# A change to a kernel

A Trainium2 kernel in raw Bass. Each change is traced through the code before it is run; then its result is given, and at the end why.

## The inputs

From the reference program:

~~~python
kernel_name = 'mk_conv_attn_hybrid_d2_conv_nchw128_12ba79'
~~~

The reference program's inputs, by name, type and shape:

~~~text
x: float32 [4, 128, 64, 64]
L0_conv_norm_w: float32 [128]
L0_conv_norm_b: float32 [128]
L0_conv_Wq: float32 [128, 128]
L0_conv_bq: float32 [128]
L0_conv_Wk: float32 [128, 128]
L0_conv_bk: float32 [128]
L0_conv_Wv: float32 [128, 128]
L0_conv_bv: float32 [128]
L0_conv_Wo: float32 [128, 128]
L0_conv_bo: float32 [128]
L1_attn_Wq: float32 [128, 128]
L1_attn_bq: float32 [128]
L1_attn_Wk: float32 [128, 128]
L1_attn_bk: float32 [128]
L1_attn_Wv: float32 [128, 128]
L1_attn_bv: float32 [128]
L1_ffn_router_w: float32 [128, 8]
L1_ffn_router_b: float32 [8]
L1_ffn_expert_w: float32 [8, 128, 128]
L1_ffn_expert_b: float32 [8, 128]
~~~

## The kernel

This version passes the check below. Parts that the changes do not touch are left out, as marked.

~~~python
import concourse.bass as bass
from concourse import mybir
from contextlib import ExitStack
def conv_attn_hybrid_kernel(nc, x, norm_w, norm_b, wq, bq, wk, bk, wv, bv_rows, wo, bo,
                            l1_wqT, l1_bq, l1_wkvT, l1_bkv_rows, router_w, router_b_rows,
                            expert_w, expert_b3, c_ident, c_center, c_mean, c_group, c_sel, c_lower,
                c_edges, out):
    fp32, bf16, fp16, i32 = mybir.dt.float32, mybir.dt.bfloat16, mybir.dt.float16, mybir.dt.int32
    ALU = mybir.AluOpType
    ACT = mybir.ActivationFunctionType
    AX = mybir.AxisListType
    B, C, N = x.shape
    P = 128
    T = 512
    NCH = N // T
    KT = N // P
    NP = KT // 2
    E = router_w.shape[1]
    GPARTS = 3
    NB = N // 256
    GN_EPS = LN_EPS = 1e-5
    TOP = 16384.0
    RSQRT_SEED = float(0x5F3759DF)
    RSQRT_STEPS = 12
    LAG = 3
    PREP_STEPS = 27
    H_STEP = 21
    GATE_STEPS = 15
    ctx = ExitStack()
    with ctx:
        def sb(name, shape, dt=fp32):
            return ctx.enter_context(nc.sbuf_tensor(name, shape, dt))
        def pb(name, shape):
            return ctx.enter_context(nc.psum_tensor(name, shape, fp32))
        def sem(name):
            return ctx.enter_context(nc.semaphore(name))
        ident = sb("ident", [P, P])
# ... lines 38 to 40 left out
        group = sb("group", [P, P])
        ones = sb("ones", [P, P])
# ... lines 43 to 45 left out
        wq_s, wk_s, wv_s, wo_s = (sb(n, [P, P]) for n in ("wq_s", "wk_s", "wv_s", "wo_s"))
        wq1_s = sb("wq1_s", [P, P])
        wkv1_s = sb("wkv1_s", [P, 2 * P])
        cols = sb("cols", [P, 6])
        gw_c, gb_c, bq_c, bk_c, bo_c, bq1_c = (cols[:, i:i + 1] for i in range(6))
        bv_s = sb("bv_s", [P, P])
# ... lines 52 to 56 left out
        xs = sb("xs", [P, N])
        qh, ql, kh, kl = (sb(n, [P, N], fp16) for n in ("qh", "ql", "kh", "kl"))
        vs = sb("vs", [P, KT, P])
        st = sb("st", [P, NP, 2 * T])
        self32 = st[0:E * GPARTS, NP - 1, 0:E * P]
        temps = st[:, :, :].rearrange("p a n -> p (a n)")
        h = temps[:, 0:N]
        qf, kf = temps[:, N:2 * N], temps[:, 2 * N:3 * N]
        qkf = temps[:, N:3 * N].rearrange("p (a n) -> p a n", a=2)
        bstats = sb("bstats", [P, NCH, 6])
        chst = sb("chst", [P, 2])
        gst = sb("gst", [P, 2])
        gsm = sb("gsm", [P, 8])
        amx = sb("amx", [P, 2, NCH])
        am2 = sb("am2", [P, 2])
        amr = sb("amr", [2, 1])
        amd = sb("amd", [2, 2])
        ag = sb("ag", [P, 2])
        iv = sb("iv", [P, 2])
        sc = sb("sc", [P, 1])
        acc = sb("acc", [P, 2, T])
        mx = acc[:, 0, :]
# ... lines 79 to 106 left out
        SB = 3
        psS = pb("psS", [P, SB, T])
        psM = pb("psM", [P, T])
        psO = pb("psO", [P, T])
        ps0 = pb("ps0", [P, T])
        ps1 = pb("ps1", [P, T])
        ps2 = pb("ps2", [P, T])
        consts_loaded, consts_made, x_loaded = sem("consts_loaded"), sem("consts_made"), sem("x_loaded")
        prep_step, group_summed, h_read = sem("prep_step"), sem("group_summed"), sem("h_read")
        q_made, kv_made = sem("q_made"), sem("kv_made")
        q_stored, kv_held, absmax_taken, absmax_turned = (
            sem(n) for n in ("q_stored", "kv_held", "absmax_taken", "absmax_turned"))
        absmax_shared, high_parts, low_parts = sem("absmax_shared"), sem("high_parts"), sem("low_parts")
        scores_ready, scores_copied, max_taken, shifted = (
            sem(n) for n in ("scores_ready", "scores_copied", "max_taken", "shifted"))
        probs_ready, pv_done, rows_added = sem("probs_ready"), sem("pv_done"), sem("rows_added")
# ... lines 123 to 126 left out
        heads_copied, heads_normed, heads_mixed, layer0_out = (
            sem(n) for n in ("heads_copied", "heads_normed", "heads_mixed", "layer0_out"))
# ... lines 129 to 136 left out
        gates_turned, gates_stored, gate_spread, gated, expert_done, result_ready, stored = (
            sem(n) for n in ("gates_turned", "gates_stored", "gate_spread", "gated", "expert_done",
                             "result_ready", "stored"))
        block = ctx.enter_context(nc.Block())
        n_const = [0]
        def walk(eng, prepare, first_scores, chunk, side):
            def image(b, n0, first):
                prepare(b, n0)
                first_scores(b, n0)
                if first:
                    for c in range(NCH - 2):
                        chunk(b, c, c, c % 2, 2)
                else:
                    chunk(b, 0, n0, 0, 2)
                    chunk(b, 1, n0 + 1, 1, 2)
                    with eng.Fori(1, NCH // 2 - 1) as twos:
                        c = twos * 2
                        chunk(b, c, n0 + c, 0, 2)
                        chunk(b, c + 1, n0 + c + 1, 1, 2)
                chunk(b, NCH - 2, n0 + NCH - 2, 0, 1)
                chunk(b, NCH - 1, n0 + NCH - 1, 1, 0)
            image(0, 0, True)
            with eng.Fori(1, B) as b:
                image(b, b * NCH, False)
            for n in range(B * NCH, B * NCH + LAG):
                for j in range(NP):
                    side(n, n % NCH, n % 2, j)
        def has(n, lag):
            return not isinstance(n, int) or lag <= n < B * NCH + lag
        def tile_in_image(c, back):
            return (c - back) % NCH if isinstance(c, int) else c - back
        @block.sync
        def _(sp):
            def const(dst, src):
                sp.dma_start(dst, src).then_inc(consts_loaded, 16)
                n_const[0] += 16
            for i, v in enumerate((norm_w, norm_b, bq, bk, bo, l1_bq)):
                const(cols[:, i:i + 1], v)
            for dst, src in ((group, c_group), (wq_s, wq), (wk_s, wk), (wv_s, wv), (bv_s, bv_rows)):
                const(dst[:, :], src)
            def load_x(b):
                sp.dma_start(xs[:, :], x[bass.ds(b, 1), :, :].rearrange("a c n -> (a c) n")).then_inc(x_loaded, 16)
            def store(m, b, j):
                sp.wait_ge(result_ready, m + 1)
                sp.dma_start(out[bass.ds(b, 1), :, j * T:(j + 1) * T].rearrange("a c n -> (a c) n"),
                             ob[:, :]).then_inc(stored, 16)
            load_x(0)
            for dst, src in ((ident, c_ident), (center, c_center), (wo_s, wo), (lower, c_lower), (wq1_s, l1_wqT),
                             (wkv1_s, l1_wkvT), (bkv1_s, l1_bkv_rows), (rw_s, router_w), (rb_s, router_b_rows),
                             (eb_s, expert_b3), (meancol, c_mean)):
                const(dst[:, :], src)
            const(self32, c_sel)
            const(edges[:, :, :].rearrange("p a n -> p (a n)"), c_edges)
            const(ew_s[:, :, :], expert_w.rearrange("e d c -> d e c"))
            for m in range(NCH - LAG):
                store(m, 0, m)
            with sp.Fori(1, B) as b:
                sp.wait_ge(layer0_out, b * NCH)
                load_x(b)
                for m in range(NCH - LAG, NCH):
                    store((b - 1) * NCH + m, b - 1, m)
                for m in range(NCH - LAG):
                    store(b * NCH + m, b, m)
            for m in range(NCH - LAG, NCH):
                store((B - 1) * NCH + m, B - 1, m)
            sp.wait_ge(stored, 16 * B * NCH)
        CONSTS = n_const[0]
        @block.gpsimd
        def _(pool):
            nc.gpsimd.memset(ones[:, :], 1.0).then_inc(consts_made, 1)
            def ln_diagonal(k, m):
                pool.wait_ge(rsqrt_step[k], RSQRT_STEPS * m + RSQRT_STEPS)
                if not (isinstance(m, int) and m == 0):
                    pool.wait_ge(ln_spread[k], m)
                nc.gpsimd.tensor_tensor(dgn[:, :, :], ident[:, :].unsqueeze(1).to_broadcast([P, 4, P]),
                                        rsm[k][:, 3, :].unsqueeze(2).to_broadcast([P, 4, P]),
                                        ALU.mult).then_inc(ln_diag[k], 1)
# ... lines 214 to 226 left out
            def mask_edges(m):
                pool.wait_ge(l1_kv_stored, 2 * m + 2)
                for s in (0, 1):
                    last = nc.gpsimd.tensor_tensor(v3[:, :, 2 * s, :], v3[:, :, 1, :],
                                                   edges[:, s, :].unsqueeze(2).to_broadcast([P, 4, P]), ALU.mult)
                last.then_inc(edges_masked, 1)
            def side(n, c, par, j):
                if j == 3 and has(n, 1):
                    ln_diagonal(0, n - 1)
                if j == 8 and has(n, 1):
                    mask_edges(n - 1)
                if j == 15 and has(n, 2):
                    ln_diagonal(1, n - 2)
            def chunk(b, c, n, par, ahead):
                for j in range(NP):
                    if j:
                        add_rows(n, j)
                    side(n, c, par, j)
                fold_rows(n)
            pool.wait_ge(consts_loaded, CONSTS)
            walk(pool, lambda b, n0: None, lambda b, n0: None, chunk, side)
        @block.scalar
        def _(act):
            act.wait_ge(consts_loaded, CONSTS)
            nc.scalar.activation(sel[:, :, :].rearrange("p a n -> p (a n)"), self32, ACT.Copy).then_inc(consts_made, 1)
            nc.scalar.activation(identb[:, :], ident[:, :], ACT.Copy).then_inc(consts_made, 1)
            def prepare(b, n0):
                for t in range(NCH):
                    act.wait_ge(q_made, NCH * b + t + 1)
                    nc.scalar.activation(qf[:, t * T:(t + 1) * T], psS[:, t % 2, :], ACT.Identity,
                                         bias=bq_c).then_inc(q_stored, 1)
                act.wait_ge(prep_step, PREP_STEPS * b + PREP_STEPS)
                for dst, src, s in ((kh, kf, 1), (qh, qf, 0)):
                    nc.scalar.activation(dst[:, :], src, ACT.Copy, scale=iv[:, s:s + 1]).then_inc(high_parts, 1)
            def copy_scores(n, k, first):
                act.wait_ge(scores_ready, KT * n + k + 1)
                if not first:
                    act.wait_ge(pv_done, NP * (n - 1) + k // 2 + 1)
                    act.wait_ge(rows_added, NP * (n - 1) + max(k // 2, 1))
                nc.scalar.activation(st[:, k // 2, (k % 2) * T:(k % 2 + 1) * T], psS[:, k % SB, :],
                                     ACT.Copy).then_inc(scores_copied, 1)
            def exponentiate(n, j):
                act.wait_ge(shifted, NP * n + j + 1)
                nc.scalar.activation(st[:, j, :], st[:, j, :], ACT.Exp, scale=sc[:, :]).then_inc(probs_ready, 1)
            def first_scores(b, n0):
                act.wait_ge(low_parts, 2 * b + 2)
                for k in range(KT):
                    copy_scores(n0, k, True)
            def ln_center(k, m):
                act.wait_ge(centered[k], m + 1)
                nc.scalar.activation(xc[:, :], ps0[:, :], ACT.Copy).then_inc(center_copied[k], 1)
                act.wait_ge(center_copied[k], m + 1)
                nc.scalar.activation(sq[:, :], xc[:, :], ACT.Square).then_inc(squared[k], 1)
            def l1_query(m, par):
                act.wait_ge(l1_q_made, m + 1)
                nc.scalar.activation(q1[:, par, :], ps0[:, :], ACT.Identity, bias=bq1_c).then_inc(l1_q_stored, 1)
            def scale_window(m, j, tiles_added):
                act.wait_ge(window_added, 4 * tiles_added)
# ... lines 285 to 295 left out
            def copy_heads(n):
                act.wait_ge(pv_done, NP * n + NP)
                nc.scalar.activation(osb[:, :], psO[:, :], ACT.Copy).then_inc(heads_copied, 1)
            def side(n, c, par, j):
                if has(n, 1):
                    if j == 1:
                        ln_center(0, n - 1)
                    if j == 5:
                        l1_query(n - 1, 1 - par)
                if has(n, 2):
                    if j == 11:
                        scale_window(n - 2, tile_in_image(c, 2), min(n, B * NCH) if isinstance(n, int) else n)
                    if j == 13:
                        ln_center(1, n - 2)
                if has(n, 3):
                    if j == 1:
                        exp_logits(n - 3)
                    if j == 3:
                        store_gates(n - 3)
            def chunk(b, c, n, par, ahead):
                for j in range(3):
                    exponentiate(n, j)
                for j in range(NP):
                    if ahead:
                        copy_scores(n + 1, 2 * j, False)
                        copy_scores(n + 1, 2 * j + 1, False)
                    side(n, c, par, j)
                    if j + 3 < NP:
                        exponentiate(n, j + 3)
                copy_heads(n)
            walk(act, prepare, first_scores, chunk, side)
        @block.vector
        def _(dve):
            v = nc.vector
            dve.wait_ge(consts_loaded, CONSTS)
            def rsqrt(var, s, step, base, k0):
                def link(ins):
                    ins.then_inc(step, 1)
                    link.k += 1
                    dve.wait_ge(step, base + link.k)
                link.k = k0
                link(v.tensor_scalar(s[1].bitcast(i32), s[0].bitcast(i32), 1, None, ALU.logical_shift_right))
# ... lines 338 to 340 left out
                    link(v.scalar_tensor_tensor(s[2], s[1], -0.5, s[0], ALU.mult, ALU.mult))
                    link(v.scalar_tensor_tensor(s[3], s[2], 1.5, s[3], ALU.add, ALU.mult))
                return link.k
            def prepare(b, n0):
                base = PREP_STEPS * b
                k = 0
                def link(ins):
                    nonlocal k
                    ins.then_inc(prep_step, 1)
                    k += 1
                    dve.wait_ge(prep_step, base + k)
                dve.wait_ge(x_loaded, 16 * b + 16)
                for t in range(NCH):
                    last = v.bn_stats(bstats[:, t, :], xs[:, t * T:(t + 1) * T])
                if not isinstance(b, int):
                    dve.wait_ge(window_scaled, n0 - 2)
                link(last)
                v.memset(mst[:, 0:2 * P], 0.0).then_inc(prep_step, 1)
                k += 1
                link(v.bn_aggr(chst[:, :], bstats[:, :, :].rearrange("p a n -> p (a n)")))
                link(v.scalar_tensor_tensor(chst[:, 1:2], chst[:, 0:1], chst[:, 0:1], chst[:, 1:2], ALU.mult, ALU.add))
                dve.wait_ge(group_summed, b + 1)
                link(v.tensor_copy(gst[:, :], ps0[:, 0:2]))
                s = [gsm[:, i:i + 1] for i in range(8)]
                link(v.scalar_tensor_tensor(s[4], gst[:, 0:1], gst[:, 0:1], gst[:, 1:2], ALU.mult, ALU.subtract))
                link(v.tensor_scalar(s[0], s[4], -1.0, GN_EPS, ALU.mult, ALU.add))
                k = rsqrt(None, s, prep_step, base, k)
                link(v.tensor_tensor(s[5], s[3], gw_c, ALU.mult))
                link(v.scalar_tensor_tensor(s[6], gst[:, 0:1], s[5], gb_c, ALU.mult, ALU.subtract))
                if not isinstance(b, int):
                    dve.wait_ge(pv_done, NP * n0)
                    dve.wait_ge(rows_added, NP * n0)
                link(v.tensor_scalar(h, xs[:, :], s[5], s[6], ALU.mult, ALU.subtract))
                for t in range(NCH):
                    i = NCH * b + t
                    tile = slice(t * T, (t + 1) * T)
                    dve.wait_ge(kv_made, i + 1)
                    v.tensor_scalar(kf[:, tile], (psS[:, 2, :], psM[:, :])[t % 2], bk_c, None, ALU.add).then_inc(kv_held, 1)
                    v.tensor_tensor(vs[:, 4 * t:4 * t + 4, :], (ps0, ps1)[t % 2][:, :].rearrange("p (a n) -> p a n", a=4),
                                    bv_s[:, :].unsqueeze(1).to_broadcast([P, 4, P]), ALU.add).then_inc(kv_held, 1)
                    dve.wait_ge(q_stored, i + 1)
                    dve.wait_ge(kv_held, 2 * i + 2)
                    last = v.tensor_reduce(amx[:, :, t:t + 1], qkf[:, :, tile], AX.X, ALU.max,
                                           apply_absolute_value=True)
                link(last)
                v.tensor_reduce(am2[:, :].unsqueeze(2), amx[:, :, :], AX.X, ALU.max).then_inc(absmax_taken, 1)
                dve.wait_ge(absmax_turned, b + 1)
                link(v.tensor_reduce(amr[:, :], ps0[0:2, 0:P], AX.X, ALU.max))
                v.tensor_scalar(amd[:, :], ident[0:2, 0:2], amr[:, :], None, ALU.mult).then_inc(prep_step, 1)
                k += 1
                dve.wait_ge(absmax_shared, b + 1)
                link(v.tensor_scalar(ag[:, :], ps0[:, 0:2], 1e-30, None, ALU.max))
                v.tensor_scalar(sc[:, :], ag[:, 0:1], ag[:, 1:2], float(C) ** -0.5 / TOP ** 2, ALU.mult, ALU.mult)
                link(v.reciprocal(iv[:, :], ag[:, :]))
                v.tensor_scalar(iv[:, :], iv[:, :], TOP, None, ALU.mult).then_inc(prep_step, 1)
                k += 1
                assert k == PREP_STEPS, k
                dve.wait_ge(prep_step, base + PREP_STEPS)
                for i, (lo, hi, src, s) in enumerate(((kl, kh, kf, 1), (ql, qh, qf, 0))):
                    dve.wait_ge(high_parts, 2 * b + i + 1)
                    v.scalar_tensor_tensor(lo[:, :], src, iv[:, s:s + 1], hi[:, :], ALU.mult,
                                           ALU.subtract).then_inc(low_parts, 1)
            def take_max(n, k):
                dve.wait_ge(scores_copied, KT * n + k + 1)
                half = acc[:, k % 2, :]
                if k < 2:
                    v.tensor_copy(half, psS[:, k % SB, :]).then_inc(max_taken, 1)
                else:
                    dve.wait_ge(max_taken, KT * n + k - 1)
                    v.tensor_tensor(half, psS[:, k % SB, :], half, ALU.max).then_inc(max_taken, 1)
            def fold_max(n):
                dve.wait_ge(max_taken, KT * n + KT)
# ... lines 413 to 416 left out
            def query_maxima(n):
                dve.wait_ge(max_turned, n + 1)
                v.tensor_reduce(mq[:, :].unsqueeze(2), ps1[:, :].rearrange("p (a n) -> p a n", a=4), AX.X,
                                ALU.max).then_inc(query_max, 1)
                dve.wait_ge(query_max, n + 1)
                if not (isinstance(n, int) and n == 0):
                    dve.wait_ge(max_spread, n)
                diagonal(dgm, mq[:, :]).then_inc(max_diag, 1)
# ... lines 425 to 435 left out
            def residual(c, n, par):
                dve.wait_ge(heads_mixed, n + 1)
                v.scalar_tensor_tensor(tt[:, par, :], ps1[:, :], bo_c, xs[:, bass.ds(c * T, T)], ALU.add,
                                       ALU.add).then_inc(layer0_out, 1)
            def shift(n, j):
                if j == 0:
                    dve.wait_ge(max_spread, n + 1)
                pair = st[:, j, :].rearrange("p (a n) -> p a n", a=2)
                v.tensor_tensor(pair, pair, psM[:, :].unsqueeze(1).to_broadcast([P, 2, T]),
                                ALU.subtract).then_inc(shifted, 1)
            def first_scores(b, n0):
                for k in range(KT):
                    take_max(n0, k)
                fold_max(n0)
                query_maxima(n0)
# ... lines 451 to 481 left out
                def link(ins):
                    ins.then_inc(gate_step, 1)
                    link.k += 1
                    dve.wait_ge(gate_step, GATE_STEPS * m + link.k)
# ... lines 486 to 518 left out
            def gate_input(m, e):
                dve.wait_ge(gate_spread, E * m + e + 1)
                if e >= 2:
                    dve.wait_ge(expert_done, E * m + e - 1)
                v.tensor_tensor(zg[:, e % 2, :], ps2[:, :], z[:, :], ALU.mult).then_inc(gated, 1)
# ... lines 524 to 528 left out
            def side(n, c, par, j):
                if has(n, 1):
                    if j == 2:
                        ln_rsqrt(0, n - 1)
                    if j == 4:
                        ln_scale(0, n - 1, y)
                    if j in (6, 7):
                        l1_keys_values(n - 1, j - 6)
                    if j in (9, 10):
                        add_windows(n - 1, tile_in_image(c, 1), j - 9)
                if has(n, 3):
                    if j == 0:
                        ln_scale(1, n - 3, z)
                    if j == 1:
                        gate_logits(n - 3)
                    if j == 2:
                        gate_weights(n - 3)
                    if 4 <= j < 4 + E:
                        gate_input(n - 3, j - 4)
                    if j == 12:
                        result(n - 3)
                if has(n, 2):
                    if j == 12:
                        l1_residual(n - 2, par)
                    if j == 14:
                        ln_rsqrt(1, n - 2)
            def chunk(b, c, n, par, ahead):
                for j in range(4):
                    shift(n, j)
                    if j == 2 and not (isinstance(c, int) and c == 0):
                        residual(c - 1, n - 1, 1 - par)
                for j in range(NP):
                    if ahead:
                        take_max(n + 1, 2 * j)
                        take_max(n + 1, 2 * j + 1)
                    side(n, c, par, j)
                    if j + 4 < NP:
                        shift(n, j + 4)
                if ahead:
                    fold_max(n + 1)
                invert_sums(n)
                if ahead:
                    query_maxima(n + 1)
                norm_heads(n)
                if not ahead:
                    residual(c, n, par)
            walk(dve, prepare, first_scores, chunk, side)
        @block.tensor
        def _(pe):
            mm = nc.tensor.matmul
            pe.wait_ge(consts_loaded, CONSTS)
            pe.wait_ge(consts_made, 3)
            def prepare(b, n0):
                pe.wait_ge(prep_step, PREP_STEPS * b + 4)
                mm(ps0[:, 0:2], group[:, :], chst[:, :], start=True, stop=True).then_inc(group_summed, 1)
                pe.wait_ge(prep_step, PREP_STEPS * b + H_STEP)
                for t in range(NCH):
                    i = NCH * b + t
                    tile = slice(t * T, (t + 1) * T)
                    if t >= 2:
                        pe.wait_ge(q_stored, i - 1)
                        pe.wait_ge(kv_held, 2 * i - 2)
                    mm(psS[:, t % 2, :], wq_s[:, :], h[:, tile], start=True, stop=True).then_inc(q_made, 1)
                    mm((psS[:, 2, :], psM[:, :])[t % 2], wk_s[:, :], h[:, tile], start=True, stop=True)
                    for u in range(4):
                        last = mm((ps0, ps1)[t % 2][:, u * P:(u + 1) * P], h[:, t * T + u * P:t * T + (u + 1) * P],
                                  wv_s[:, :], start=True, stop=True)
                    last.then_inc(kv_made, 1)
                pe.wait_ge(absmax_taken, b + 1)
                mm(ps0[0:2, 0:P], am2[:, :], ident[:, :], start=True, stop=True).then_inc(absmax_turned, 1)
                pe.wait_ge(prep_step, PREP_STEPS * b + PREP_STEPS - 3)
                mm(ps0[:, 0:2], ones[0:2, :], amd[:, :], start=True, stop=True).then_inc(absmax_shared, 1)
            def scores(n, c, k, after_image=False):
                if k >= SB:
                    pe.wait_ge(max_taken, KT * n + k - SB + 1)
                elif not after_image:
                    pe.wait_ge(max_taken, KT * (n - 1) + KT - (KT - 1 - k) % SB)
                qs = bass.ds(c * T, T)
                key = slice(k * P, (k + 1) * P)
                dst = psS[:, k % SB, :]
                mm(dst, kh[:, key], qh[:, qs], start=True, stop=False)
                mm(dst, kh[:, key], ql[:, qs], start=False, stop=False)
                mm(dst, kl[:, key], qh[:, qs], start=False, stop=True).then_inc(scores_ready, 1)
# ... lines 612 to 619 left out
            def turn_max(n):
                pe.wait_ge(max_folded, n + 1)
                for u in range(4):
                    last = nc.tensor.transpose(ps1[:, u * P:(u + 1) * P], mx[:, u * P:(u + 1) * P], ident[:, :])
                last.then_inc(max_turned, 1)
# ... lines 625 to 628 left out
            def sum_rows(n):
                pe.wait_ge(rows_added, NP * n + NP)
                for u in range(4):
                    last = mm(ps2[:, u:u + 1], rs[:, u * P:(u + 1) * P], ones[:, 0:1], start=True, stop=True)
                last.then_inc(sums_ready, 1)
            def spread_sums(n):
                pe.wait_ge(sums_diag, n + 1)
                mm(ps2[:, :], ones[:, :], dgl[:, :, :].rearrange("p a n -> p (a n)"), start=True,
                   stop=True).then_inc(sums_spread, 1)
            def mix_heads(n):
                pe.wait_ge(heads_normed, n + 1)
                mm(ps1[:, :], wo_s[:, :], osb[:, :], start=True, stop=True).then_inc(heads_mixed, 1)
            def first_scores(b, n0):
                pe.wait_ge(low_parts, 2 * b + 2)
                for k in range(KT):
                    scores(n0, 0, k, True)
                turn_max(n0)
                for k in range(SB):
                    scores(n0 + 1, 1, k)
                spread_max(n0)
            def ln_center(k, m, src, ready):
                pe.wait_ge(ready, m + 1)
                if k == 0 and not (isinstance(m, int) and m < 2):
                    pe.wait_ge(normed[1], m - 1)
                mm(ps0[:, :], center[:, :], src, start=True, stop=True).then_inc(centered[k], 1)
# ... lines 654 to 702 left out
            def spread_gate(m, e):
                if e:
                    pe.wait_ge(gated, E * m + e)
                mm(ps2[:, :], sel[:, e, :], gT[:, :], start=True, stop=True).then_inc(gate_spread, 1)
            def expert(m, e):
                pe.wait_ge(gated, E * m + e + 1)
                mm(ps1[:, :], ew_s[:, e, :], zg[:, e % 2, :], start=False, stop=(e == E - 1)).then_inc(expert_done, 1)
            def side(n, c, par, j):
                if has(n, 3):
                    if j == 0:
                        ln_spread_rsqrt(1, n - 3)
                    if j == 1:
                        router(n - 3)
                    if j == 3:
                        turn_gates(n - 3)
                    if j == 4:
                        expert_bias(n - 3)
                        spread_gate(n - 3, 0)
                    if 4 < j < 4 + E:
                        spread_gate(n - 3, j - 4)
                        expert(n - 3, j - 5)
                    if j == 4 + E:
                        expert(n - 3, E - 1)
                if has(n, 1):
                    if j == 1:
# ... lines 728 to 736 left out
                    if j in (9, 10):
                        l1_block(n - 1, j - 9)
                if has(n, 2):
                    if j == 12:
                        l1_attend(n - 2, par)
                    if j == 13:
                        ln_center(1, n - 2, t1[:, :], t1_ready)
                    if j == 14:
                        ln_variance(1, n - 2)
            def chunk(b, c, n, par, ahead):
                for j in range(NP):
                    values(n, j)
                    if ahead:
                        for k in (2 * j, 2 * j + 1):
                            if k >= SB:
                                scores(n + 1, c + 1, k)
                    side(n, c, par, j)
                if has(n, 3):
                    pe.wait_ge(result_ready, n - 2)
                sum_rows(n)
                if ahead:
                    turn_max(n + 1)
                if ahead == 2:
                    for k in range(SB):
                        scores(n + 2, c + 2, k)
                if ahead:
                    spread_max(n + 1)
                spread_sums(n)
                mix_heads(n)
            walk(pe, prepare, first_scores, chunk, side)
def kernel(**inputs):
    import numpy as np
# ... lines 769 to 780 left out
    group = np.zeros((c, c), f)
# ... lines 782 to 795 left out
    arrays = {
# ... lines 797 to 807 left out
        "expert_b3": np.ascontiguousarray(np.tile(arr("L1_ffn_expert_b"), (3, 1))),
# ... lines 809 to 813 left out
    args = [nc.dram_tensor(n, a.shape, mybir.dt.float32, kind="ExternalInput").ap() for n, a in arrays.items()]
    args.append(nc.dram_tensor("out", (b, c, hh * ww), mybir.dt.float32, kind="ExternalOutput").ap())
# ... lines 816 to 819 left out
~~~

## The check

Each version is built for the chip and then run in the instruction-level simulator with its race detector on. The run must end, and the outputs must be finite and agree with the reference within bounds. A version can fail by a data race, a semaphore race, a deadlock, NaN or inf, wrong values, a read of memory that it has not written, or a refusal by the build. The simulator fills memory that was never written with NaN and refuses most reads of bytes that still belong to an earlier tile.

## Change 1, to the kernel above

~~~diff
--- before.py
+++ after.py
@@ -14,17 +14,19 @@
     T = 512
     NCH = N // T
     KT = N // P
+    GROUP_CH = 4
     NP = KT // 2
     E = router_w.shape[1]
     GPARTS = 3
     NB = N // 256
     GN_EPS = LN_EPS = 1e-5
-    TOP = 16384.0
+    XHAT_MAX = float(GROUP_CH * N) ** 0.5
+    TOP = 32768.0
     RSQRT_SEED = float(0x5F3759DF)
     RSQRT_STEPS = 12
     LAG = 3
-    PREP_STEPS = 27
-    H_STEP = 21
+    SETUP_STEPS = 13
+    PREP_STEPS = 20
     GATE_STEPS = 15
     ctx = ExitStack()
     with ctx:
@@ -61,18 +63,19 @@
         self32 = st[0:E * GPARTS, NP - 1, 0:E * P]
         temps = st[:, :, :].rearrange("p a n -> p (a n)")
         h = temps[:, 0:N]
-        qf, kf = temps[:, N:2 * N], temps[:, 2 * N:3 * N]
-        qkf = temps[:, N:3 * N].rearrange("p (a n) -> p a n", a=2)
+        wabs = temps[:, N:N + 2 * P].rearrange("p (a n) -> p a n", a=2)
         bstats = sb("bstats", [P, NCH, 6])
         chst = sb("chst", [P, 2])
         gst = sb("gst", [P, 2])
         gsm = sb("gsm", [P, 8])
-        amx = sb("amx", [P, 2, NCH])
-        am2 = sb("am2", [P, 2])
+        cabs = sb("cabs", [P, 4])
+        most = sb("most", [P, 1])
+        bound = sb("bound", [P, 2])
         amr = sb("amr", [2, 1])
         amd = sb("amd", [2, 2])
         ag = sb("ag", [P, 2])
-        iv = sb("iv", [P, 2])
+        pw = sb("pw", [P, 2])
+        ipw = sb("ipw", [P, 2])
         sc = sb("sc", [P, 1])
         acc = sb("acc", [P, 2, T])
         mx = acc[:, 0, :]
@@ -112,11 +115,11 @@
         ps1 = pb("ps1", [P, T])
         ps2 = pb("ps2", [P, T])
         consts_loaded, consts_made, x_loaded = sem("consts_loaded"), sem("consts_made"), sem("x_loaded")
-        prep_step, group_summed, h_read = sem("prep_step"), sem("group_summed"), sem("h_read")
-        q_made, kv_made = sem("q_made"), sem("kv_made")
-        q_stored, kv_held, absmax_taken, absmax_turned = (
-            sem(n) for n in ("q_stored", "kv_held", "absmax_taken", "absmax_turned"))
-        absmax_shared, high_parts, low_parts = sem("absmax_shared"), sem("high_parts"), sem("low_parts")
+        setup_step, abs_made, bounds_made, bounds_turned, bounds_shared = (
+            sem(n) for n in ("setup_step", "abs_made", "bounds_made", "bounds_turned", "bounds_shared"))
+        prep_step, group_summed, h_ready = sem("prep_step"), sem("group_summed"), sem("h_ready")
+        q_made, k_made, v_made = sem("q_made"), sem("k_made"), sem("v_made")
+        high_parts, low_parts, v_stored = sem("high_parts"), sem("low_parts"), sem("v_stored")
         scores_ready, scores_copied, max_taken, shifted = (
             sem(n) for n in ("scores_ready", "scores_copied", "max_taken", "shifted"))
         probs_ready, pv_done, rows_added = sem("probs_ready"), sem("pv_done"), sem("rows_added")
@@ -159,7 +162,7 @@
             with eng.Fori(1, B) as b:
                 image(b, b * NCH, False)
             for n in range(B * NCH, B * NCH + LAG):
-                for j in range(NP):
+                for j in range(NP + 1):
                     side(n, n % NCH, n % 2, j)
         def has(n, lag):
             return not isinstance(n, int) or lag <= n < B * NCH + lag
@@ -174,13 +177,18 @@
                 const(cols[:, i:i + 1], v)
             for dst, src in ((group, c_group), (wq_s, wq), (wk_s, wk), (wv_s, wv), (bv_s, bv_rows)):
                 const(dst[:, :], src)
-            def load_x(b):
-                sp.dma_start(xs[:, :], x[bass.ds(b, 1), :, :].rearrange("a c n -> (a c) n")).then_inc(x_loaded, 16)
+            def load_x(b, t):
+                tile = slice(t * T, (t + 1) * T)
+                sp.dma_start(xs[:, tile], x[bass.ds(b, 1), :, tile].rearrange("a c n -> (a c) n")).then_inc(x_loaded, 16)
+            def next_x(b, t):
+                sp.wait_ge(layer0_out, b * NCH + t + 1)
+                load_x(b + 1, t)
             def store(m, b, j):
                 sp.wait_ge(result_ready, m + 1)
                 sp.dma_start(out[bass.ds(b, 1), :, j * T:(j + 1) * T].rearrange("a c n -> (a c) n"),
                              ob[:, :]).then_inc(stored, 16)
-            load_x(0)
+            for t in range(NCH):
+                load_x(0, t)
             for dst, src in ((ident, c_ident), (center, c_center), (wo_s, wo), (lower, c_lower), (wq1_s, l1_wqT),
                              (wkv1_s, l1_wkvT), (bkv1_s, l1_bkv_rows), (rw_s, router_w), (rb_s, router_b_rows),
                              (eb_s, expert_b3), (meancol, c_mean)):
@@ -188,17 +196,17 @@
             const(self32, c_sel)
             const(edges[:, :, :].rearrange("p a n -> p (a n)"), c_edges)
             const(ew_s[:, :, :], expert_w.rearrange("e d c -> d e c"))
-            for m in range(NCH - LAG):
-                store(m, 0, m)
-            with sp.Fori(1, B) as b:
-                sp.wait_ge(layer0_out, b * NCH)
-                load_x(b)
-                for m in range(NCH - LAG, NCH):
-                    store((b - 1) * NCH + m, b - 1, m)
-                for m in range(NCH - LAG):
-                    store(b * NCH + m, b, m)
-            for m in range(NCH - LAG, NCH):
-                store((B - 1) * NCH + m, B - 1, m)
+            for t in range(NCH):
+                next_x(0, t)
+                if t >= LAG - 1:
+                    store(t - LAG + 1, 0, t - LAG + 1)
+            with sp.Fori(1, B - 1) as b:
+                for t in range(NCH):
+                    next_x(b, t)
+                    m = t - LAG + 1
+                    store(b * NCH + m, b if m >= 0 else b - 1, m % NCH)
+            for m in range((B - 1) * NCH - LAG + 1, B * NCH):
+                store(m, m // NCH, m % NCH)
             sp.wait_ge(stored, 16 * B * NCH)
         CONSTS = n_const[0]
         @block.gpsimd
@@ -235,7 +243,7 @@
                     ln_diagonal(0, n - 1)
                 if j == 8 and has(n, 1):
                     mask_edges(n - 1)
-                if j == 15 and has(n, 2):
+                if j == NP and has(n, 2):
                     ln_diagonal(1, n - 2)
             def chunk(b, c, n, par, ahead):
                 for j in range(NP):
@@ -243,6 +251,7 @@
                         add_rows(n, j)
                     side(n, c, par, j)
                 fold_rows(n)
+                side(n, c, par, NP)
             pool.wait_ge(consts_loaded, CONSTS)
             walk(pool, lambda b, n0: None, lambda b, n0: None, chunk, side)
         @block.scalar
@@ -250,14 +259,20 @@
             act.wait_ge(consts_loaded, CONSTS)
             nc.scalar.activation(sel[:, :, :].rearrange("p a n -> p (a n)"), self32, ACT.Copy).then_inc(consts_made, 1)
             nc.scalar.activation(identb[:, :], ident[:, :], ACT.Copy).then_inc(consts_made, 1)
+            nc.scalar.activation(wabs[:, 0, :], wq_s[:, :], ACT.Abs).then_inc(abs_made, 1)
+            nc.scalar.activation(wabs[:, 1, :], wk_s[:, :], ACT.Abs).then_inc(abs_made, 1)
+            nc.scalar.activation(cabs[:, :], cols[:, 0:4], ACT.Abs).then_inc(abs_made, 1)
+            act.wait_ge(setup_step, SETUP_STEPS)
             def prepare(b, n0):
                 for t in range(NCH):
-                    act.wait_ge(q_made, NCH * b + t + 1)
-                    nc.scalar.activation(qf[:, t * T:(t + 1) * T], psS[:, t % 2, :], ACT.Identity,
-                                         bias=bq_c).then_inc(q_stored, 1)
-                act.wait_ge(prep_step, PREP_STEPS * b + PREP_STEPS)
-                for dst, src, s in ((kh, kf, 1), (qh, qf, 0)):
-                    nc.scalar.activation(dst[:, :], src, ACT.Copy, scale=iv[:, s:s + 1]).then_inc(high_parts, 1)
+                    i = NCH * b + t
+                    tile = slice(t * T, (t + 1) * T)
+                    act.wait_ge(k_made, i + 1)
+                    nc.scalar.activation(kh[:, tile], (psS[:, 2, :], psM[:, :])[t % 2], ACT.Identity,
+                                         bias=bk_c).then_inc(high_parts, 1)
+                    act.wait_ge(q_made, i + 1)
+                    nc.scalar.activation(qh[:, tile], psS[:, t % 2, :], ACT.Identity,
+                                         bias=bq_c).then_inc(high_parts, 1)
             def copy_scores(n, k, first):
                 act.wait_ge(scores_ready, KT * n + k + 1)
                 if not first:
@@ -269,7 +284,6 @@
                 act.wait_ge(shifted, NP * n + j + 1)
                 nc.scalar.activation(st[:, j, :], st[:, j, :], ACT.Exp, scale=sc[:, :]).then_inc(probs_ready, 1)
             def first_scores(b, n0):
-                act.wait_ge(low_parts, 2 * b + 2)
                 for k in range(KT):
                     copy_scores(n0, k, True)
             def ln_center(k, m):
@@ -303,14 +317,14 @@
                     if j == 5:
                         l1_query(n - 1, 1 - par)
                 if has(n, 2):
-                    if j == 11:
+                    if j == 12:
                         scale_window(n - 2, tile_in_image(c, 2), min(n, B * NCH) if isinstance(n, int) else n)
-                    if j == 13:
+                    if j == 14:
                         ln_center(1, n - 2)
                 if has(n, 3):
                     if j == 1:
                         exp_logits(n - 3)
-                    if j == 3:
+                    if j == 4:
                         store_gates(n - 3)
             def chunk(b, c, n, par, ahead):
                 for j in range(3):
@@ -341,6 +355,32 @@
                     link(v.scalar_tensor_tensor(s[2], s[1], -0.5, s[0], ALU.mult, ALU.mult))
                     link(v.scalar_tensor_tensor(s[3], s[2], 1.5, s[3], ALU.add, ALU.mult))
                 return link.k
+            def setup():
+                k = 0
+                def link(ins):
+                    nonlocal k
+                    ins.then_inc(setup_step, 1)
+                    k += 1
+                    dve.wait_ge(setup_step, k)
+                dve.wait_ge(abs_made, 3)
+                link(v.scalar_tensor_tensor(most[:, :], cabs[:, 0:1], XHAT_MAX, cabs[:, 1:2], ALU.mult, ALU.add))
+                dve.wait_ge(bounds_made, 1)
+                link(v.tensor_tensor(bound[:, :], ps0[:, 0:2], cabs[:, 2:4], ALU.add))
+                dve.wait_ge(bounds_turned, 1)
+                link(v.tensor_reduce(amr[:, :], ps0[0:2, 0:P], AX.X, ALU.max))
+                link(v.tensor_scalar(amd[:, :], ident[0:2, 0:2], amr[:, :], None, ALU.mult))
+                dve.wait_ge(bounds_shared, 1)
+                link(v.tensor_scalar(ag[:, :], ps0[:, 0:2], 1e-15, 1.0 / TOP, ALU.max, ALU.mult))
+                link(v.reciprocal(ipw[:, :], ag[:, :]))
+                link(v.tensor_scalar(pw[:, :].bitcast(i32), ipw[:, :].bitcast(i32), 0x7F800000, None, ALU.bitwise_and))
+                link(v.reciprocal(ipw[:, :], pw[:, :]))
+                link(v.tensor_scalar(sc[:, :], ipw[:, 0:1], ipw[:, 1:2], float(C) ** -0.5, ALU.mult, ALU.mult))
+                link(v.tensor_scalar(wq_s[:, :], wq_s[:, :], pw[:, 0:1], None, ALU.mult))
+                link(v.tensor_scalar(wk_s[:, :], wk_s[:, :], pw[:, 1:2], None, ALU.mult))
+                link(v.tensor_scalar(bq_c, bq_c, pw[:, 0:1], None, ALU.mult))
+                link(v.tensor_scalar(bk_c, bk_c, pw[:, 1:2], None, ALU.mult))
+                assert k == SETUP_STEPS, k
+            setup()
             def prepare(b, n0):
                 base = PREP_STEPS * b
                 k = 0
@@ -349,7 +389,7 @@
                     ins.then_inc(prep_step, 1)
                     k += 1
                     dve.wait_ge(prep_step, base + k)
-                dve.wait_ge(x_loaded, 16 * b + 16)
+                dve.wait_ge(x_loaded, 16 * NCH * (b + 1))
                 for t in range(NCH):
                     last = v.bn_stats(bstats[:, t, :], xs[:, t * T:(t + 1) * T])
                 if not isinstance(b, int):
@@ -360,7 +400,7 @@
                 link(v.bn_aggr(chst[:, :], bstats[:, :, :].rearrange("p a n -> p (a n)")))
                 link(v.scalar_tensor_tensor(chst[:, 1:2], chst[:, 0:1], chst[:, 0:1], chst[:, 1:2], ALU.mult, ALU.add))
                 dve.wait_ge(group_summed, b + 1)
-                link(v.tensor_copy(gst[:, :], ps0[:, 0:2]))
+                link(v.tensor_copy(gst[:, :], ps1[:, 0:2]))
                 s = [gsm[:, i:i + 1] for i in range(8)]
                 link(v.scalar_tensor_tensor(s[4], gst[:, 0:1], gst[:, 0:1], gst[:, 1:2], ALU.mult, ALU.subtract))
                 link(v.tensor_scalar(s[0], s[4], -1.0, GN_EPS, ALU.mult, ALU.add))
@@ -370,35 +410,25 @@
                 if not isinstance(b, int):
                     dve.wait_ge(pv_done, NP * n0)
                     dve.wait_ge(rows_added, NP * n0)
-                link(v.tensor_scalar(h, xs[:, :], s[5], s[6], ALU.mult, ALU.subtract))
+                def normalise(t):
+                    tile = slice(t * T, (t + 1) * T)
+                    v.tensor_scalar(h[:, tile], xs[:, tile], s[5], s[6], ALU.mult, ALU.subtract).then_inc(h_ready, 1)
+                assert k == PREP_STEPS, k
+                normalise(0)
+                normalise(1)
                 for t in range(NCH):
                     i = NCH * b + t
                     tile = slice(t * T, (t + 1) * T)
-                    dve.wait_ge(kv_made, i + 1)
-                    v.tensor_scalar(kf[:, tile], (psS[:, 2, :], psM[:, :])[t % 2], bk_c, None, ALU.add).then_inc(kv_held, 1)
-                    v.tensor_tensor(vs[:, 4 * t:4 * t + 4, :], (ps0, ps1)[t % 2][:, :].rearrange("p (a n) -> p a n", a=4),
-                                    bv_s[:, :].unsqueeze(1).to_broadcast([P, 4, P]), ALU.add).then_inc(kv_held, 1)
-                    dve.wait_ge(q_stored, i + 1)
-                    dve.wait_ge(kv_held, 2 * i + 2)
-                    last = v.tensor_reduce(amx[:, :, t:t + 1], qkf[:, :, tile], AX.X, ALU.max,
-                                           apply_absolute_value=True)
-                link(last)
-                v.tensor_reduce(am2[:, :].unsqueeze(2), amx[:, :, :], AX.X, ALU.max).then_inc(absmax_taken, 1)
-                dve.wait_ge(absmax_turned, b + 1)
-                link(v.tensor_reduce(amr[:, :], ps0[0:2, 0:P], AX.X, ALU.max))
-                v.tensor_scalar(amd[:, :], ident[0:2, 0:2], amr[:, :], None, ALU.mult).then_inc(prep_step, 1)
-                k += 1
-                dve.wait_ge(absmax_shared, b + 1)
-                link(v.tensor_scalar(ag[:, :], ps0[:, 0:2], 1e-30, None, ALU.max))
-                v.tensor_scalar(sc[:, :], ag[:, 0:1], ag[:, 1:2], float(C) ** -0.5 / TOP ** 2, ALU.mult, ALU.mult)
-                link(v.reciprocal(iv[:, :], ag[:, :]))
-                v.tensor_scalar(iv[:, :], iv[:, :], TOP, None, ALU.mult).then_inc(prep_step, 1)
-                k += 1
-                assert k == PREP_STEPS, k
-                dve.wait_ge(prep_step, base + PREP_STEPS)
-                for i, (lo, hi, src, s) in enumerate(((kl, kh, kf, 1), (ql, qh, qf, 0))):
-                    dve.wait_ge(high_parts, 2 * b + i + 1)
-                    v.scalar_tensor_tensor(lo[:, :], src, iv[:, s:s + 1], hi[:, :], ALU.mult,
+                    if t + 2 < NCH:
+                        normalise(t + 2)
+                    dve.wait_ge(v_made, i + 1)
+                    v.tensor_tensor(vs[:, 4 * t:4 * t + 4, :], (ps1, ps2)[t % 2][:, :].rearrange("p (a n) -> p a n", a=4),
+                                    bv_s[:, :].unsqueeze(1).to_broadcast([P, 4, P]), ALU.add).then_inc(v_stored, 1)
+                    dve.wait_ge(high_parts, 2 * i + 1)
+                    v.scalar_tensor_tensor(kl[:, tile], (psS[:, 2, :], psM[:, :])[t % 2], bk_c, kh[:, tile], ALU.add,
+                                           ALU.subtract).then_inc(low_parts, 1)
+                    dve.wait_ge(high_parts, 2 * i + 2)
+                    v.scalar_tensor_tensor(ql[:, tile], psS[:, t % 2, :], bq_c, qh[:, tile], ALU.add,
                                            ALU.subtract).then_inc(low_parts, 1)
             def take_max(n, k):
                 dve.wait_ge(scores_copied, KT * n + k + 1)
@@ -543,20 +573,20 @@
                         gate_logits(n - 3)
                     if j == 2:
                         gate_weights(n - 3)
-                    if 4 <= j < 4 + E:
-                        gate_input(n - 3, j - 4)
-                    if j == 12:
+                    if 5 <= j < 5 + E:
+                        gate_input(n - 3, j - 5)
+                    if j == 13:
                         result(n - 3)
                 if has(n, 2):
-                    if j == 12:
+                    if j == 13:
                         l1_residual(n - 2, par)
-                    if j == 14:
+                    if j == 15:
                         ln_rsqrt(1, n - 2)
             def chunk(b, c, n, par, ahead):
                 for j in range(4):
                     shift(n, j)
-                    if j == 2 and not (isinstance(c, int) and c == 0):
-                        residual(c - 1, n - 1, 1 - par)
+                if not (isinstance(c, int) and c == 0):
+                    residual(c - 1, n - 1, 1 - par)
                 for j in range(NP):
                     if ahead:
                         take_max(n + 1, 2 * j)
@@ -566,9 +596,8 @@
                         shift(n, j + 4)
                 if ahead:
                     fold_max(n + 1)
+                    query_maxima(n + 1)
                 invert_sums(n)
-                if ahead:
-                    query_maxima(n + 1)
                 norm_heads(n)
                 if not ahead:
                     residual(c, n, par)
@@ -578,26 +607,33 @@
             mm = nc.tensor.matmul
             pe.wait_ge(consts_loaded, CONSTS)
             pe.wait_ge(consts_made, 3)
+            pe.wait_ge(abs_made, 3)
+            pe.wait_ge(setup_step, 1)
+            for i in range(2):
+                last = mm(ps0[:, i:i + 1], wabs[:, i, :], most[:, :], start=True, stop=True)
+            last.then_inc(bounds_made, 1)
+            pe.wait_ge(setup_step, 2)
+            mm(ps0[0:2, 0:P], bound[:, :], ident[:, :], start=True, stop=True).then_inc(bounds_turned, 1)
+            pe.wait_ge(setup_step, 4)
+            mm(ps0[:, 0:2], ones[0:2, :], amd[:, :], start=True, stop=True).then_inc(bounds_shared, 1)
+            pe.wait_ge(setup_step, SETUP_STEPS)
             def prepare(b, n0):
                 pe.wait_ge(prep_step, PREP_STEPS * b + 4)
-                mm(ps0[:, 0:2], group[:, :], chst[:, :], start=True, stop=True).then_inc(group_summed, 1)
-                pe.wait_ge(prep_step, PREP_STEPS * b + H_STEP)
+                mm(ps1[:, 0:2], group[:, :], chst[:, :], start=True, stop=True).then_inc(group_summed, 1)
                 for t in range(NCH):
                     i = NCH * b + t
                     tile = slice(t * T, (t + 1) * T)
+                    pe.wait_ge(h_ready, i + 1)
                     if t >= 2:
-                        pe.wait_ge(q_stored, i - 1)
-                        pe.wait_ge(kv_held, 2 * i - 2)
+                        pe.wait_ge(v_stored, i - 1)
+                    for u in range(4):
+                        last = mm((ps1, ps2)[t % 2][:, u * P:(u + 1) * P], h[:, t * T + u * P:t * T + (u + 1) * P],
+                                  wv_s[:, :], start=True, stop=True)
+                    last.then_inc(v_made, 1)
+                    if t >= 2:
+                        pe.wait_ge(low_parts, 2 * i - 2)
+                    mm((psS[:, 2, :], psM[:, :])[t % 2], wk_s[:, :], h[:, tile], start=True, stop=True).then_inc(k_made, 1)
                     mm(psS[:, t % 2, :], wq_s[:, :], h[:, tile], start=True, stop=True).then_inc(q_made, 1)
-                    mm((psS[:, 2, :], psM[:, :])[t % 2], wk_s[:, :], h[:, tile], start=True, stop=True)
-                    for u in range(4):
-                        last = mm((ps0, ps1)[t % 2][:, u * P:(u + 1) * P], h[:, t * T + u * P:t * T + (u + 1) * P],
-                                  wv_s[:, :], start=True, stop=True)
-                    last.then_inc(kv_made, 1)
-                pe.wait_ge(absmax_taken, b + 1)
-                mm(ps0[0:2, 0:P], am2[:, :], ident[:, :], start=True, stop=True).then_inc(absmax_turned, 1)
-                pe.wait_ge(prep_step, PREP_STEPS * b + PREP_STEPS - 3)
-                mm(ps0[:, 0:2], ones[0:2, :], amd[:, :], start=True, stop=True).then_inc(absmax_shared, 1)
             def scores(n, c, k, after_image=False):
                 if k >= SB:
                     pe.wait_ge(max_taken, KT * n + k - SB + 1)
@@ -639,7 +675,8 @@
                 pe.wait_ge(heads_normed, n + 1)
                 mm(ps1[:, :], wo_s[:, :], osb[:, :], start=True, stop=True).then_inc(heads_mixed, 1)
             def first_scores(b, n0):
-                pe.wait_ge(low_parts, 2 * b + 2)
+                pe.wait_ge(low_parts, 2 * NCH * b + 2 * NCH)
+                pe.wait_ge(v_stored, NCH * b + NCH)
                 for k in range(KT):
                     scores(n0, 0, k, True)
                 turn_max(n0)
@@ -713,15 +750,15 @@
                         ln_spread_rsqrt(1, n - 3)
                     if j == 1:
                         router(n - 3)
-                    if j == 3:
+                    if j == 4:
                         turn_gates(n - 3)
-                    if j == 4:
+                    if j == 5:
                         expert_bias(n - 3)
                         spread_gate(n - 3, 0)
-                    if 4 < j < 4 + E:
-                        spread_gate(n - 3, j - 4)
-                        expert(n - 3, j - 5)
-                    if j == 4 + E:
+                    if 5 < j < 5 + E:
+                        spread_gate(n - 3, j - 5)
+                        expert(n - 3, j - 6)
+                    if j == 5 + E:
                         expert(n - 3, E - 1)
                 if has(n, 1):
                     if j == 1:
@@ -737,32 +774,35 @@
                     if j in (9, 10):
                         l1_block(n - 1, j - 9)
                 if has(n, 2):
-                    if j == 12:
+                    if j == 13:
                         l1_attend(n - 2, par)
-                    if j == 13:
+                    if j == 14:
                         ln_center(1, n - 2, t1[:, :], t1_ready)
-                    if j == 14:
+                    if j == 15:
                         ln_variance(1, n - 2)
             def chunk(b, c, n, par, ahead):
+                side(n, c, par, 0)
                 for j in range(NP):
                     values(n, j)
+                    if j == 0 and not (isinstance(c, int) and c == 0):
+                        mix_heads(n - 1)
                     if ahead:
                         for k in (2 * j, 2 * j + 1):
                             if k >= SB:
                                 scores(n + 1, c + 1, k)
-                    side(n, c, par, j)
-                if has(n, 3):
-                    pe.wait_ge(result_ready, n - 2)
-                sum_rows(n)
+                    if j:
+                        side(n, c, par, j)
                 if ahead:
                     turn_max(n + 1)
                 if ahead == 2:
                     for k in range(SB):
                         scores(n + 2, c + 2, k)
+                sum_rows(n)
                 if ahead:
                     spread_max(n + 1)
                 spread_sums(n)
-                mix_heads(n)
+                if not ahead:
+                    mix_heads(n)
             walk(pe, prepare, first_scores, chunk, side)
 def kernel(**inputs):
     import numpy as np
~~~

### Trace

1. The diff by hunk.
- Constants: GROUP_CH, XHAT_MAX, TOP 32768, SETUP_STEPS 13, PREP_STEPS 20; H_STEP goes.
- Buffers: `qf`, `kf`, `amx`, `am2` and `iv` go. `wabs` (inside `st`), `cabs`, `most`, `bound`, `pw` and `ipw` come.
- Semaphores: the setup set, `h_ready`, `k_made`, `v_made`, `v_stored`.
- Drain: `range(NP + 1)`.
- sync: x loaded per tile; loads and stores interleaved.
- gpsimd: `ln_diagonal(1, ..)` moves after `fold_rows`.
- scalar: three Abs; `prepare` writes `kh`, `qh` from PSUM; some side slots move by one.
- vector: `setup()`; `prepare` tiled; `residual` after four shifts; `query_maxima` before `invert_sums`.
- tensor: setup matmuls; v goes to ps1/ps2; `side(.., 0)` leads; `mix_heads(n - 1)` follows `values(n, 0)`; the `result_ready` wait goes.

2. Step counts. Setup links: most, bound, amr, amd (4), ag, reciprocal, and, reciprocal, sc (9), wq, wk, bq, bk (13), equal to SETUP_STEPS. Prepare: `last` 1, memset 2, aggr 3, chst 4, gst 5, s4 6, s0 7. The passing code had h at H_STEP 21, with s5 and s6 just before, so `rsqrt(None, ..)` contributes 11: 18, s5 19, s6 20. The new assert meets 20. The group matmul's wait of 20b + 4 still lands on the chst update.

3. Are the new setup bytes written before they are read? `wabs` occupies columns 4096..4351 of `temps` if N = 4096 (the j slots reaching 15 imply NP = 16, NCH = 8). That is `st[:, 4]`; `self32` is in slot 15 and h in slots 0..3. ACT writes `wabs` and `cabs`; DVE and PE wait `abs_made` 3. PE waits `setup_step` 1 for `most`, 2 for `bound`, 4 for `amd`; `ones` is covered by `consts_made` 3. Each ps0 overwrite follows the DVE read: `bounds_turned` is behind step 2 and `bounds_shared` behind step 4, after the amr read at step 3. The in-place `wq_s`, `wk_s`, `bq_c`, `bk_c` updates come after `abs_made`, and PE and ACT wait for 13 before using them.

4. Arithmetic. `most` = |gw|·XHAT_MAX + |gb| bounds |h| if a group has 4 channels, since a normalised value of n elements cannot exceed sqrt(n). The builder of `group` is left out. `bound` adds |bias| to |W|ᵀ·most. `pw` keeps only the exponent bits of TOP/bound, so |q|·pw ≤ 32768, inside fp16. The Trainium skill's page on DVE scalar operands says bit-vector immediates are raw 32-bit patterns, so 0x7F800000 is the right mask. `sc` = (1/pw_q)(1/pw_k)C^-0.5 undoes both scales. The bound is loose: a typical q lands in the tens or hundreds, where high plus low fp16 still keep about 22 bits. Values hold.

5. Tiled prepare, image b, i = 8b + t. For t = 0, PE waits `h_ready` 8b + 1, writes ps1, then psS bank 2 and psS bank 0. For t = 1: ps2, psM, psS bank 1. For t = 2: `v_stored` i − 1 says tile t − 2 was stored, and `low_parts` 2i − 2 equals both halves through tile t − 2. Because `low_parts` follows `high_parts`, ACT's read is covered too. For t = 7 the same arithmetic gives 2i − 2 = 16b + 12, tiles 0..5. Can ACT and DVE read one bank together? `kl` waits `high_parts` 2i + 1, after ACT finished `kh`; meanwhile ACT reads the q bank, a different one. `ql` waits 2i + 2. The operands are one PSUM tensor and one fp16 SBUF tensor, which is legal by the PSUM page's limit of one PSUM tensor input.

6. Who clears ps1 and ps2 before the group matmul and v? ps1[:, 0:2] is read by the gst copy, a link before `h_ready`. The earlier image's last ps1 reader is `residual(c, n)`, whose `layer0_out` gates `next_x`, whose load gates `x_loaded`, before `prep_step` 4. `norm_heads` precedes `mix_heads` through `heads_normed`.

7. The removed ACT wait on `low_parts`: does `copy_scores` overwrite h too early? It waits `scores_ready`; PE issues these scores only after `low_parts` 16b + 16 and `v_stored` 8b + 8, so every matmul reading h has ended.

8. x traffic. Tile t of image b + 1 loads after `layer0_out` 8b + t + 1, the residual that last reads that slice. DVE waits 128(b + 1), the full total, so partial increments cannot pass it; image b + 1's increments need residuals issued after the wait for b. SP queue: t = 2 waits residual(2), in chunk 3, then stores result 0, also chunk 3. t = 6 stores result 4, in chunk 7; t = 7 loads after residual(7), before store(5), whose result is in chunk 8. In the loop, b = 1, t = 0 waits residual(8) in chunk 9, then stores 6, produced in chunk 9. The tail covers (B−1)·8 − 2 to 8B − 1. No store blocks a load that its own result needs.

9. Chunk reordering. `shift(n, 0..3)` no longer waits behind `residual`, so `values(n, 0)` can obtain probabilities; then PE runs `mix_heads(n - 1)`, and `residual(n - 1)` proceeds. No cycle there. End of chunk: `turn_max(n+1)`, `sum_rows(n)`, `spread_max(n+1)`, `spread_sums(n)`; DVE does `query_maxima(n+1)` then `invert_sums(n)`. Each producer precedes its consumer. ps1 holds turned maxima until `query_maxima`, and `mix_heads(n - 1)` waits `heads_normed`, later on DVE. `osb`: `copy_heads(n)` waits `pv_done` of the last j, after `mix_heads(n - 1)` on PE.

10. Removed `result_ready` wait. Result(n − 3) at DVE j = 13 precedes `fold_max(n + 1)`, which `turn_max` waits for before writing ps1; without ahead, `mix_heads(n)` waits `heads_normed`, also later. ps2: the last `expert` waits `gated` for every gate read before `sum_rows`.

11. `side(.., 0)` now runs `ln_spread_rsqrt(1, n - 3)` before `mix_heads(n - 1)`, so the former `heads_normed` wait no longer precedes it. Does it write ps2, which `norm_heads` may still read? Its body is left out; no printed line shows a ps2 output. The same holds for `turn_gates` moved to j = 4. The pool's `dgn` stays ordered: `ln_diagonal(0)` needs `rsqrt_step[0]`, made after `ln_scale(1)` on DVE.

12. Side slots shift together: expert 5..5+E, result 13, attend 13, center 14, variance and rsqrt 15, diagonal NP. The drain's NP + 1 trips include the last.

13. Weighing: no printed line gives a fault. The riskiest new access is the k and q PSUM banks rewritten every second tile while ACT and DVE read them, closed by `pe.wait_ge(low_parts, 2 * i - 2)`. The residual doubt is the unseen bank of `ln_spread_rsqrt`, which would give a race. The forecast is a pass.

Verdict before the run: it passes the check (chance of passing: 75 in 100).

### Result

The version passed the check.

## Why change 1 passed

A near version failed with a semaphore race:

~~~text
SemaphoreRace: DVE (I-6508) waits for semaphore $102 x_loaded >= 240, which can be met by SP (I-106) (incremented it to 240) and also by SP (I-110) (incremented it to 256): on hardware the wait may pass after either.
~~~

From that version to this one:

~~~diff
--- before.py
+++ after.py
@@ -390,6 +390,6 @@
                     k += 1
                     dve.wait_ge(prep_step, base + k)
+                dve.wait_ge(x_loaded, 16 * NCH * (b + 1))
                 for t in range(NCH):
-                    dve.wait_ge(x_loaded, 16 * (NCH * b + t + 1))
                     last = v.bn_stats(bstats[:, t, :], xs[:, t * T:(t + 1) * T])
                 if not isinstance(b, int):
~~~

The pass is easiest to lose at `x_loaded`, because the load of one image is now eight DMAs on one semaphore. `dve.wait_ge(x_loaded, 16 * NCH * (b + 1))` asks for 128 per image, the sum of all eight. For b = 1 that is 256. No further load can add to it early: a load of image 2 needs `sp.wait_ge(layer0_out, b * NCH + t + 1)`, 9 or more, and that residual stands on DVE behind this very wait. So 256 means sixteen complete loads.

The near version waited inside the loop for `16 * (NCH * b + t + 1)`. The message's 240 is b = 1, t = 6, fifteen loads. SP issues load 6 and load 7 with `layer0_out` and a store between them, but nothing waits for load 6 to land, or for this DVE wait to pass, before load 7 starts. Hence I-106 (to 240) and I-110 (to 256) can both meet the wait.

The rule comes from the message and the Trainium skill's DMA page: engines finish independently, and when two DMAs in flight share one semaphore, early increments of the later one can fill the count. On a chip `bn_stats` could then read a tile still landing (not run). `normalise` and `residual` follow the same full wait on DVE.

The trace in hindsight. The forecast was right. Step 8 decided it: "the full total, so partial increments cannot pass it", joined with the fact that the next image's increments need residuals issued after the wait. The last step, however, ranked the k and q banks as riskiest; the near run points to `x_loaded`.

Step 9 is false in "`shift(n, 0..3)` no longer waits behind `residual`": the old loop called `residual` after `shift(n, 2)`, so only `shift(n, 3)` stood behind it. The conclusion there survives.

Step 4 rested on the left-out builder of `group`, step 6 on `norm_heads`, and step 11 on `ln_spread_rsqrt` and `ln_scale`. The result shows that the checker found no ps2 race in the doubt of step 11; a chip run is not run. The message's 240 and 256 agree with NCH = 8, which step 3 inferred.

To carry over. When one load is split into several DMAs on one semaphore, check that every increment a wait does not count is ordered after that wait or after the increments it counts.
